# A change to a kernel

A Trainium2 kernel in raw Bass. Each change is traced through the code before it is run; then its result is given, and at the end why.

## The inputs

The reference program's inputs, by name, type and shape:

~~~text
x: float32 [2, 1024, 256]
cond_256: float32 [2, 64]
L0_cond_q_right: float32 [4, 64]
L0_cond_spectral_gate: float32 [1, 1, 1, 64]
L1_cond_Wq: float32 [256, 256]
L1_cond_Wk: float32 [256, 256]
L1_cond_Wv: float32 [256, 256]
L1_cond_Wo: float32 [256, 256]
L1_cond_g1w: float32 [256, 64]
L1_cond_g1b: float32 [256]
L1_cond_b1w: float32 [256, 64]
L1_cond_b1b: float32 [256]
L1_cond_g2w: float32 [256, 64]
L1_cond_g2b: float32 [256]
L1_cond_b2w: float32 [256, 64]
L1_cond_b2b: float32 [256]
L1_cond_gate_w: float32 [1024, 256]
L1_cond_hid_w: float32 [1024, 256]
L1_cond_out_w: float32 [256, 1024]
~~~

## The kernel

This version passes the check below. Parts that the changes do not touch are left out, as marked.

~~~python
import concourse.bass as bass
from concourse import mybir
from contextlib import ExitStack
P = 128
BATCH, SEQ, D = 2, 1024, 256
HEADS, DH = 16, 16
HIDDEN = 1024
QUAT = D // 4
DT = 64
TOK = BATCH * SEQ
NT = TOK // P
CT = 4
CW = CT * P
NCH = NT // CT
BCH = NCH // BATCH
KT = D // P
GH = 4
NG = BATCH * HEADS // GH
LT = SEQ // P
HALF = 512
NHALF = SEQ // HALF
HT_Q = HALF // P
VW = DH + 1
Q_PARTS = ((0, 3), (1, 2), (2, 1))
K_PARTS = (0, 1, 2, 0, 1, 0)
PROD_ROWS = DH * len(K_PARTS)
ALL_ROWS = PROD_ROWS + 3
SLOTS = 3
EB = 3
PR = 8
LEAD = 10
HT = HIDDEN // P
QEPS, NEPS = 1e-8, 1e-6
def build(nc, x, cond, q_right, gate, wq, wk, wv, wo, g1w, g1b, b1w, b1b, g2w, g2b, b2w, b2b,
          gate_w, hid_w, out_w, out):
    f32, f32r, bf16 = mybir.dt.float32, mybir.dt.float32r, mybir.dt.bfloat16
    ALU, ACT, AX = mybir.AluOpType, mybir.ActivationFunctionType, mybir.AxisListType
    ctx = ExitStack()
    with ctx:
        def sb(name, shape, dt, scope=None):
            return (scope or ctx).enter_context(nc.sbuf_tensor(name, shape, dt))
        def sem(name):
            return ctx.enter_context(nc.semaphore(name))
        ident = sb("ident", [P, P], f32)
        ident_bf = sb("ident_bf", [P, P], bf16)
        x1 = sb("x1", [P, NT, D], f32)
        attn = sb("attn", [P, NT, D], f32)
        wo_hi, wo_lo = (sb(f"wo_{s}", [P, KT, D], f32r) for s in ("hi", "lo"))
        gb = sb("gb", [P, BATCH, 8], f32)
        sumsq = sb("sumsq", [P, 2, NT], f32)
        ms = sb("ms", [P, 2, NT], f32)
        inv_rms = sb("inv_rms", [P, 2, NT], f32)
        neg_half = sb("neg_half", [P, CT], f32)
        qc = sb("qc", [P, 15], f32)
# ... lines 55 to 77 left out
        x_t = [sb(f"x_t{i}", [P, KT, CW], f32, scope_p) for i in range(2)]
        xs = [sb(f"xs{i}", [P, CT, D], f32, scope_p) for i in range(2)]
        xf = sb("xf", [P, KT, CW], f32, scope_p)
        xn_hi = [sb(f"xn_hi{i}", [P, KT, CW], f32r, scope_p) for i in range(2)]
        xn_lo = [sb(f"xn_lo{i}", [P, KT, CW], f32r, scope_p) for i in range(2)]
        qk_rest = [sb(f"qk_rest{i}", [P, CW], f32, scope_p) for i in range(3)]
        qk_parts = [sb(f"qk_parts{i}", [P, 3, CW], bf16, scope_p) for i in range(4)]
# ... lines 85 to 95 left out
        yn_f = sb("yn_f", [P, KT, CW], f32, scope_b)
        yn_hi = [sb(f"yn_hi{i}", [P, KT, CW], f32r, scope_b) for i in range(BCH)]
        yn_lo = [sb(f"yn_lo{i}", [P, KT, CW], f32r, scope_b) for i in range(BCH)]
        scope_b.close()
        yn_hi += [sb(f"yn_hi{i}", [P, KT, CW], f32r) for i in range(BCH, NCH)]
        yn_lo += [sb(f"yn_lo{i}", [P, KT, CW], f32r) for i in range(BCH, NCH)]
        silu_g = [sb(f"silu_g{i}", [P, CW], f32) for i in range(2)]
        h_f = [sb(f"h_f{i}", [P, CW], f32) for i in range(2)]
        h_hi = [sb(f"h_hi{i}", [P, CW], f32r) for i in range(3)]
        h_lo = [sb(f"h_lo{i}", [P, CW], f32r) for i in range(3)]
        psum = ctx.enter_context(nc.psum_tensor("psum", [P, 8, 512], f32))
        scr_qk = nc.dram_tensor("scr_qk", (2, 3, D, TOK), bf16, kind="Internal").ap()
        scr_max = nc.dram_tensor("scr_max", (NG * NHALF, 3, GH * HALF), bf16, kind="Internal").ap()
        plan, bank_total = {}, [0] * 8
        before = {}
        def plan_tile(key, bank):
            before[key] = bank_total[bank]
            bank_total[bank] += 1
            plan[key] = (len(plan), bank, bank_total[bank])
        def qkv(c):
            return [("QK", c, j) for j in range(4)] + [("V", c, pair) for pair in range(2)]
        NSTEP = NG * NHALF * LT
        UNITS = NG * GH * LT
        GU = GH * LT
        HU = GH * HT_Q
        T_AT = 4
        first_items = ([("max", u) for u in range(HU + T_AT)] + [("T", 0)]
                       + [("max", u) for u in range(HU + T_AT, HU + LEAD)])
        def unit(u):
            half, h, t = u % GU // HU, u % HU // HT_Q, u % HT_Q
            return u // GU, h, half * HT_Q + t
        half_done = NSTEP // BATCH
        placed = {half_done + d: item for d, item in (
            (3, ("a_T", 0, 0)), (5, ("a_T", 0, 1)), (7, ("WO", 0, 0)), (9, ("WO", 0, 1)),
            (11, ("a_T", 1, 0)), (13, ("a_T", 1, 1)), (15, ("WO", 1, 0)), (18, ("WO", 1, 1)),
            (20, ("y_T", 0, 0)), (22, ("y_T", 0, 1)), (30, ("y_T", 1, 0)), (32, ("y_T", 1, 1)))}
        fw_first = half_done + 40
        for r in range(6):
            placed[fw_first + 4 * r] = ("FW", 2 * r)
            placed[fw_first + 4 * r + 1] = ("FW", 2 * r + 1)
        fw_loads = {fw_first - 6: 0} | {fw_first + 4 * r - 2: r for r in range(1, 6)}
        square_steps = {half_done + 9: (0, 0), half_done + 11: (0, 1), half_done + 17: (1, 0), half_done + 20: (1, 1)}
        mean_steps = {half_done + 13: 0, half_done + 22: 1}
        scale_steps = {half_done + 15: 0, half_done + 25: 1}
        def max_items(step):
            items = []
            if step % LT == 1 and step > LT:
                items.append(("O", step // LT - 1))
            if step in placed:
                items.append(placed[step])
            first = HU + LEAD + 2 * step
            if first % HU == T_AT and first // HU - 1 < NG * NHALF:
                items.append(("T", first // HU - 1))
            items += [("max", u) for u in (first, first + 1) if u < UNITS]
            return items
        max_no = {}
        for item in first_items + [i for step in range(NSTEP + 2) for i in max_items(step)]:
            max_no[item] = len(max_no)
        prep = [("x_T", 0), ("W",), ("L0", 0), ("SC", 0), ("x_T", 1), ("L0", 1), ("SC", 1), ("xs_T", 0)]
        prep += [("x_T", 2), ("L0", 2), ("xs_T", 1)] + qkv(0)[:2] + [("SC", 2)] + qkv(0)[2:] + qkv(1)
        prep += [("switch",), ("xs_T", 2), ("x_T", 3), ("L0", 3), ("SC", 3)]
        tail, pending = qkv(2) + [("xs_T", 3)] + qkv(3), list(first_items)
        for i, what in enumerate(tail):
            prep.append(what)
            take = -(-len(pending) // (len(tail) - i))
            prep += [("item", it) for it in pending[:take]]
            pending = pending[take:]
        ring, width = [0], [8]
        plan_tile(("par",), 7)
        def plan_ring(key):
            plan_tile(key, 8 - width[0] + ring[0] % width[0])
            ring[0] += 1
        before_items = [0] * 8
        for step in prep:
            if step[0] == "switch":
                before_items = list(bank_total)
                width[0], ring[0] = 4, 0
            elif step[0] == "W":
                for i in range(4):
                    plan_ring(("W", i))
            elif step[0] in ("x_T", "L0", "xs_T"):
                for i in range(2):
                    plan_ring((*step, i))
            elif step[0] in ("QK", "V"):
                plan_ring(step)
        prep_total = list(bank_total)
        OUT_LAG = 2
        ffn_units = [(c, ht) for c in range(NCH) for ht in range(HT)]
        fin = ([("F", 0), ("a_T", 2, 0), ("a_T", 2, 1), ("F", 1), ("WO", 2, 0), ("WO", 2, 1), ("F", 2),
                ("a_T", 3, 0), ("a_T", 3, 1), ("SC", 2), ("F", 3), ("WO", 3, 0), ("WO", 3, 1), ("F", 4),
                ("y_T", 2, 0), ("y_T", 2, 1), ("F", 5), ("SC", 3), ("F", 6), ("y_T", 3, 0), ("y_T", 3, 1)]
               + [("F", n) for n in range(7, len(ffn_units) + OUT_LAG)])
        for step in fin:
            if step[0] == "F":
                n = step[1]
                if n < len(ffn_units):
                    plan_ring(("gate", n))
                    plan_ring(("hid", n))
                if n >= OUT_LAG and ffn_units[n - OUT_LAG][1] == HT - 1:
                    for tt in range(CT):
                        plan_tile(("out", ffn_units[n - OUT_LAG][0], tt), tt)
            elif step[0] != "SC":
                plan_ring(step)
        par_loaded = sem("par_loaded")
        cond_loaded = sem("cond_loaded")
# ... lines 201 to 213 left out
        ms_ready = sem("ms_ready")
        inv_ready = sem("inv_ready")
        xs_ready = sem("xs_ready")
        xn_hi_ready = sem("xn_hi_ready")
        xn_lo_ready = sem("xn_lo_ready")
        part1_ready = sem("part1_ready")
        part2_ready = sem("part2_ready")
# ... lines 221 to 244 left out
        def wait_filled(eng, *key):
            eng.wait_ge(tile_filled, plan[key][0] + 1)
        def wait_evacuated(eng, *key):
            eng.wait_ge(evacuated[plan[key][1]], plan[key][2])
        def wait_bank(eng, *key):
            if before[key]:
                eng.wait_ge(evacuated[plan[key][1]], before[key])
        def bank_of(*key):
            return psum[:, plan[key][1], :]
        def free_sem(*key):
            return evacuated[plan[key][1]]
        def max_slot(item):
            s = 2 * (max_no[item] % 2)
            return psum[:, s:s + 2, :]
        def e_bank(e):
            return psum[:, 4 + e % EB, :]
        O_BANK = psum[:, 7, :]
        def gb_col(b, norm, off, kt):
            i = 4 * norm + 2 * off + kt
            return gb[:, b, i:i + 1]
        def wait_h_used(eng, n):
            c, ht = ffn_units[n]
            if ht == HT - 1:
                wait_filled(eng, "out", c, CT - 1)
            else:
                eng.wait_ge(h_used, c * (HT - 1) + ht + 1)
        def wait_item(eng, *item):
            eng.wait_ge(max_used, max_no[item] + 1)
        def fw_dst(n, part):
            r, i = n // 2, n % 2
            if r < 4:
                w, half = r // 2, r % 2
                return (fw_hi, fw_lo)[part][:, w, i, half * 512:half * 512 + 512]
            ht = 4 * (r - 4) + 2 * i
            return (fo_hi, fo_lo)[part][:, ht:ht + 2, :].rearrange("p a d -> p (a d)")
        def wait_preparation(eng):
            wait_filled(eng, "V", NCH - 1, 1)
            eng.wait_ge(parts_ready, 4 * NCH)
            for j in range(4):
                eng.wait_ge(parts_saved[j], 16 * NCH)
        block = ctx.enter_context(nc.Block())
        @block.sync
        def _(sp):
# ... lines 288 to 295 left out
            def load_x(c):
                sp.dma_start(x_in[c % 2][:, :, :],
                             x[c // BCH, (c % BCH) * CW:(c % BCH + 1) * CW, :].rearrange("(t p) d -> p t d", p=P)
                             ).then_inc(x_loaded[c], 16)
            load_x(1)
# ... lines 301 to 308 left out
            def save_parts(c):
                for j in range(4):
                    sp.wait_ge(parts_ready, 4 * c + j + 1)
                    ch = (j % 2) * P
                    sp.dma_start(scr_qk[j // 2, :, ch:ch + P, c * CW:(c + 1) * CW].rearrange("a p t -> p a t"),
                                 qk_parts[j][:, :, :]).then_inc(parts_saved[j], 16)
            def load_stack(g):
# ... lines 316 to 318 left out
                for j in range(4):
                    sp.wait_ge(parts_saved[j], 16 * BCH * (b + 1))
                ch, tok = slice(hg * GH * DH, (hg + 1) * GH * DH), slice(b * SEQ, (b + 1) * SEQ)
                row = 0
# ... lines 323 to 332 left out
            def load_max(n):
                slot, half = n // NHALF % SLOTS, n % NHALF
                sp.wait_ge(max_used, max_no["T", n] + 1)
                sp.dma_start(scr_max[n].rearrange("a (q l) -> (a q) l", l=P), nmax_t[:, :]).then_inc(nmax_saved, 16)
                sp.wait_ge(nmax_saved, 16 * (n + 1))
                sp.dma_start(q_st[slot][PROD_ROWS:ALL_ROWS, :, half * HALF:(half + 1) * HALF],
                             scr_max[n].rearrange("a (h l) -> a h l", h=GH)
                             ).then_inc(max_loaded[NHALF * slot + half], 16)
            for c in range(2, NCH):
                wait_filled(sp, "x_T", c - 2, 1)
                load_x(c)
            for c in range(BCH):
                save_parts(c)
            load_stack(0)
            save_parts(BCH)
            load_stack(1)
            load_max(0)
            save_parts(BCH + 1)
            load_stack(2)
            for g in range(1, NG):
# ... lines 353 to 357 left out
            for c in range(NCH):
                for tt in range(CT):
                    wait_evacuated(sp, "out", c, tt)
                sp.dma_start(out[c // BCH, (c % BCH) * CW:(c % BCH + 1) * CW, :].rearrange("(t p) d -> p t d", p=P),
                             attn[:, c * CT:(c + 1) * CT, :]).then_inc(stored, 16)
            sp.wait_ge(stored, 16 * NCH)
        @block.gpsimd
        def _(pool):
# ... lines 366 to 379 left out
            def low_part(c):
                for kt in range(KT):
                    pool.wait_ge(xn_hi_ready, KT * c + kt + 1)
                    nc.gpsimd.tensor_tensor(xn_lo[c % 2][:, kt, :], xf[:, kt, :],
                                            xn_hi[c % 2][:, kt, :].bitcast(f32), ALU.subtract
                                            ).then_inc(xn_lo_ready, 1)
            def inverse_root(norm, c):
                pool.wait_ge(ms_ready, NCH * norm + c + 1)
                t = slice(c * CT, (c + 1) * CT)
                nc.gpsimd.tensor_tensor(inv_rms[:, norm, t], ms[:, norm, t], neg_half[:, :], ALU.pow
                                        ).then_inc(inv_ready, 1)
            def third_part(c, j):
                n = 4 * c + j
                pool.wait_ge(part2_ready, n + 1)
                nc.gpsimd.tensor_tensor(qk_parts[j][:, 2, :], qk_rest[n % 3][:, :], qk_parts[j][:, 1, :],
                                        ALU.subtract).then_inc(parts_ready, 1)
            def add_residuals(c):
                t = slice(c * CT, (c + 1) * CT)
                nc.gpsimd.tensor_tensor(x1[:, t, :], x1[:, t, :], attn[:, t, :], ALU.add).then_inc(x12_ready, 1)
            def low_part2(c, kt):
                pool.wait_ge(yn_hi_ready, KT * c + kt + 1)
                nc.gpsimd.tensor_tensor(yn_lo[c][:, kt, :], yn_f[:, kt, :], yn_hi[c][:, kt, :].bitcast(f32),
                                        ALU.subtract).then_inc(yn_lo_ready, 1)
            for step in prep:
                if step[0] == "SC":
                    inverse_root(0, step[1])
                elif step[0] == "xs_T" and step[1] >= BCH:
                    low_part(step[1])
                elif step[0] == "QK":
                    third_part(step[1], step[2])
            for c in range(BCH):
                inverse_root(1, c)
                for pair in range(2):
# ... lines 413 to 417 left out
            for step in fin:
                if step[0] == "SC":
                    inverse_root(1, step[1])
                elif step[0] == "WO" and step[2] == 1:
                    c = step[1]
                    for pair in range(2):
                        wait_evacuated(pool, "WO", c, pair)
                    add_residuals(c)
                elif step[0] == "y_T":
                    low_part2(step[1], step[2])
                elif step[0] == "F" and 1 <= step[1] <= len(ffn_units):
                    n = step[1] - 1
                    pool.wait_ge(h_hi_ready, n + 1)
                    nc.gpsimd.tensor_tensor(h_lo[n % 3][:, :], h_f[n % 2][:, :], h_hi[n % 3][:, :].bitcast(f32),
                                            ALU.subtract).then_inc(h_lo_ready, 1)
        @block.scalar
        def _(act):
# ... lines 435 to 437 left out
            def copy_x_t(c):
                for kt in range(KT):
                    wait_filled(act, "x_T", c, kt)
                    if c >= 2 and kt == 0:
                        wait_filled(act, "L0", c - 2, 1)
                    nc.scalar.activation(x_t[c % 2][:, kt, :], bank_of("x_T", c, kt), ACT.Copy
                                         ).then_inc(free_sem("x_T", c, kt), 1)
            def sum_squares(norm, t, src):
                n = norm * NT + t
                if n >= 2:
                    act.wait_ge(squares_done, n - 1)
                nc.scalar.activation(squares[:, n % 2, :], src, ACT.Square, accum_out=sumsq[:, norm, t:t + 1]
                                     ).then_inc(squares_done, 1)
            def copy_x1(c):
                for pair in range(2):
                    t = c * CT + 2 * pair
                    src = bank_of("L0", c, pair).rearrange("p (t d) -> p t d", t=2)
                    wait_filled(act, "L0", c, pair)
                    for i in range(2):
                        sum_squares(0, t + i, src[:, i, :])
                    nc.scalar.activation(x1[:, t:t + 2, :], src, ACT.Copy).then_inc(free_sem("L0", c, pair), 1)
            def norm_affine(norm, c, kt):
                b = c // BCH
                key = ("y_T" if norm else "xs_T", c, kt)
                act.wait_ge(gb_ready, 1)
                if c:
                    act.wait_ge(yn_lo_ready if norm else xn_lo_ready, KT * (c - 1) + kt + 1)
                wait_filled(act, *key)
                nc.scalar.activation((yn_f if norm else xf)[:, kt, :], bank_of(*key), ACT.Identity,
                                     scale=gb_col(b, norm, 0, kt), bias=gb_col(b, norm, 1, kt)
                                     ).then_inc(free_sem(*key), 1)
            def part1(c, j):
                wait_filled(act, "QK", c, j)
                if c:
                    act.wait_ge(parts_saved[j], 16 * c)
                nc.scalar.activation(qk_parts[j][:, 0, :], bank_of("QK", c, j), ACT.Copy,
                                     scale=DH ** -0.5 if j < 2 else 1.0).then_inc(part1_ready, 1)
            def part2(n):
                c, j = n // 4, n % 4
                wait_evacuated(act, "QK", c, j)
                nc.scalar.activation(qk_parts[j][:, 1, :], qk_rest[n % 3][:, :], ACT.Copy).then_inc(part2_ready, 1)
            for step in prep:
                what, rest = step[0], step[1:]
                if what == "x_T":
                    copy_x_t(*rest)
                elif what == "W":
                    for i in range(4):
                        wait_filled(act, "W", i)
                        dst = w_hi[:, i, :, :] if i < 3 else wo_hi[:, :, :]
                        nc.scalar.activation(dst, bank_of("W", i).rearrange("p (k d) -> p k d", k=KT), ACT.Copy
                                             ).then_inc(w_hi_ready, 1)
                elif what == "L0":
                    copy_x1(*rest)
                elif what == "xs_T":
                    for kt in range(KT):
                        norm_affine(0, *rest, kt)
                elif what == "QK":
                    part1(*rest)
                    if rest[1]:
                        part2(4 * rest[0] + rest[1] - 1)
                elif what == "V":
                    c, pair = rest
                    if pair == 0:
                        part2(4 * c + 3)
                    if c == 0:
                        act.wait_ge(consts_ready, 4)
                    t = c * CT + 2 * pair
                    wait_filled(act, "V", c, pair)
                    nc.scalar.activation(v_sb[:, t:t + 2, :, 0:DH],
                                         bank_of("V", c, pair).rearrange("p (t h d) -> p t h d", t=2, d=DH),
                                         ACT.Copy).then_inc(free_sem("V", c, pair), 1)
            wait_preparation(act)
            for s in range(NSTEP + 1):
                if s < NSTEP:
                    for h in range(GH):
                        e = GH * s + h
                        act.wait_ge(scores_filled, e + 1)
                        if s >= PR // GH and h == 0:
                            act.wait_ge(pv_done, s - PR // GH + 1)
                        nc.scalar.activation(prob[e % PR][:, :], e_bank(e), ACT.Exp).then_inc(exp_done, 1)
                if s and s % LT == 0:
                    o = s // LT - 1
                    act.wait_ge(pv_done, s)
                    if o:
                        act.wait_ge(max_filled, max_no["O", o - 1] + 1)
                    nc.scalar.activation(ot[:, :], O_BANK, ACT.Copy).then_inc(o_copied, 1)
                if s in square_steps:
                    c, pair = square_steps[s]
                    wait_item(act, "WO", c, pair)
                    for i in range(2):
                        sum_squares(1, c * CT + 2 * pair + i, attn[:, c * CT + 2 * pair + i, :])
                if s in fw_loads:
                    r = fw_loads[s]
                    if r:
                        act.wait_ge(max_filled, max_no["FW", 2 * r - 1] + 1)
                    if r < 4:
                        src = (gate_w, hid_w)[r // 2][(r % 2) * 512:(r % 2 + 1) * 512, :]
                        act.dma_start(f_raw[:, :, :], src.rearrange("(t p) d -> p t d", p=P)).then_inc(f_loaded, 16)
                    else:
                        act.dma_start(f_raw[:, :, :].rearrange("p a d -> p (a d)").rearrange("p (t n) -> p t n", t=KT),
                                      out_w[:, (r - 4) * 512:(r - 3) * 512].rearrange("(t p) n -> p t n", p=P)
                                      ).then_inc(f_loaded, 16)
            def high_hidden(n):
                wait_evacuated(act, "hid", n)
                if n >= 3:
                    wait_h_used(act, n - 3)
                nc.scalar.activation(h_hi[n % 3][:, :], h_f[n % 2][:, :], ACT.Copy).then_inc(h_hi_ready, 1)
            for step in fin:
                what, rest = step[0], step[1:]
                if what == "a_T":
                    c, kt = rest
                    wait_filled(act, "a_T", c, kt)
                    nc.scalar.activation(at_hi[:, kt, :], bank_of("a_T", c, kt), ACT.Copy).then_inc(at_hi_ready, 1)
                elif what == "WO":
                    c, pair = rest
# ... lines 553 to 555 left out
                elif what == "y_T":
                    norm_affine(1, *rest)
                elif what == "F":
                    n = rest[0]
# ... lines 560 to 568 left out
        def _(dve):
            steps = [0]
            def link(ins):
                steps[0] += 1
                ins.then_inc(vector_step, 1)
                dve.wait_ge(vector_step, steps[0])
# ... lines 575 to 587 left out
            for j, row in enumerate(signed):
                part = slice(QUAT * (j % 2), QUAT * (j % 2) + QUAT)
                for k, i in enumerate(row):
                    last = nc.vector.tensor_copy(right[part, j // 2, k:k + 1], small[part, 12 + i:13 + i])
            link(last)
            tmp = small[:, 32:40].rearrange("p (t k) -> p t k", t=KT)
            cross = small[:, 40:48].rearrange("p (t k) -> p t k", t=KT)
            def r(k):
                return right[:, :, k:k + 1]
            for k, (a, b, op) in enumerate(((1, 2, ALU.add), (3, 2, ALU.subtract), (1, 3, ALU.subtract),
                                            (2, 1, ALU.subtract))):
                last = nc.vector.tensor_tensor(tmp[:, :, k:k + 1], r(a), r(b), op)
            link(last)
            nc.vector.scalar_tensor_tensor(out=cross[:, :, 0:1], in0=tmp[:, :, 0:1], scalar=-1.0, in1=r(3),
                                           op0=ALU.mult, op1=ALU.subtract)
            link(nc.vector.tensor_tensor(cross[:, :, 1:4], tmp[:, :, 1:4], r(0).to_broadcast([P, KT, 3]), ALU.add))
            link(nc.vector.tensor_scalar(small[:, 48:56], small[:, 40:48], small[:, 21:22], None, ALU.mult))
# ... lines 605 to 610 left out
            for kt in range(KT):
                diag = rot[:, kt, kt * P:(kt + 1) * P]
                last = nc.vector.tensor_tensor(diag, diag, ident[:, :], ALU.add)
            last.then_inc(rot_ready, 1)
            dve.wait_ge(cond_loaded, 16 * 5)
            for b in range(BATCH):
                link(nc.vector.tensor_tensor(gprod[:, :, :], gw[:, :, :],
                                             cond_bc[:, b:b + 1, :].to_broadcast([P, 8, DT]), ALU.mult))
                link(nc.vector.reduce_sum(gb[:, b, :], gprod[:, :, :], AX.X))
                last = nc.vector.tensor_tensor(gb[:, b, :], gb[:, b, :], qc[:, 7:15], ALU.add)
            last.then_inc(gb_ready, 1)
            def mean_squares(norm, c):
                t = slice(c * CT, (c + 1) * CT)
                nc.vector.tensor_scalar(ms[:, norm, t], sumsq[:, norm, t], 1.0 / D, NEPS, ALU.mult, ALU.add
                                        ).then_inc(ms_ready, 1)
            def scale_tokens(norm, c, src, dst, ready):
                dve.wait_ge(inv_ready, NCH * norm + c + 1)
                for i in range(CT):
                    n = c * CT + i
                    last = nc.vector.tensor_scalar(dst[:, i, :], src[:, n, :], inv_rms[:, norm, n:n + 1], None,
                                                   ALU.mult)
                last.then_inc(ready, 1)
            def item_of_max_slot(item):
                what, n = item[0], item[1]
                slot = max_slot(item)
                dve.wait_ge(max_filled, max_no[item] + 1)
                if what == "max":
# ... lines 638 to 640 left out
                    if n % HU == HU - 1:
                        all_max = nmax[:, b, :, :].rearrange("p h t -> p (h t)")
                        dve.wait_ge(max_used, max_no[item] + 1)
                        link(nc.vector.tensor_copy(nmax_parts[:, 0, :], all_max))
                        link(nc.vector.tensor_tensor(nmax_rest[:, :], all_max, nmax_parts[:, 0, :], ALU.subtract))
                        link(nc.vector.tensor_copy(nmax_parts[:, 1, :], nmax_rest[:, :]))
                        nc.vector.tensor_tensor(nmax_parts[:, 2, :], nmax_rest[:, :], nmax_parts[:, 1, :],
                                                ALU.subtract).then_inc(nmax_split, 1)
                elif what == "T":
                    if n:
# ... lines 651 to 653 left out
                    o = slot[:, 0, :].rearrange("p (t h d) -> p t h d", t=CT, h=GH)
                    g, half = n // NHALF, n % NHALF
                    b, hg = g // (NG // BATCH), g % (NG // BATCH)
                    t = b * LT + half * CT
                    if n:
                        wait_item(dve, "O", n - 1)
                    link(nc.vector.reciprocal(rsum[:, :, :, :], o[:, :, :, DH:VW]))
                    nc.vector.tensor_tensor(
                        attn[:, t:t + CT, hg * GH * DH:(hg + 1) * GH * DH].rearrange("p t (h d) -> p t h d", d=DH),
                        o[:, :, :, 0:DH], rsum[:, :, :, :].to_broadcast([P, CT, GH, DH]), ALU.mult
                    ).then_inc(max_used, 1)
                elif what == "a_T":
                    kt = item[2]
                    link(nc.vector.tensor_copy(at_hi[:, kt, :], slot[:, 0, :]))
                    nc.vector.tensor_tensor(at_lo[:, kt, :], slot[:, 0, :], at_hi[:, kt, :].bitcast(f32), ALU.subtract
                                            ).then_inc(max_used, 1)
                elif what == "FW":
                    link(nc.vector.tensor_copy(fw_dst(n, 0), slot[:, 0, :]))
                    nc.vector.tensor_tensor(fw_dst(n, 1), slot[:, 0, :], fw_dst(n, 0).bitcast(f32), ALU.subtract
                                            ).then_inc(max_used, 1)
                elif what == "WO":
                    t = n * CT + 2 * item[2]
                    nc.vector.tensor_tensor(attn[:, t:t + 2, :], slot[:, 0, :].rearrange("p (t d) -> p t d", t=2),
                                            x1[:, t:t + 2, :], ALU.add).then_inc(max_used, 1)
                else:
                    kt = item[2]
                    if n:
                        dve.wait_ge(yn_lo_ready, KT * (n - 1) + kt + 1)
                    nc.vector.tensor_scalar(yn_f[:, kt, :], slot[:, 0, :], gb_col(n // BCH, 1, 0, kt),
                                            gb_col(n // BCH, 1, 1, kt), ALU.mult, ALU.add).then_inc(max_used, 1)
                    wait_item(dve, *item)
                    nc.vector.tensor_copy(yn_hi[n][:, kt, :], yn_f[:, kt, :]).then_inc(yn_hi_ready, 1)
            for step in prep:
                what, rest = step[0], step[1:]
                if what == "W":
                    for i in range(4):
                        dve.wait_ge(w_hi_ready, i + 1)
                        hi, lo = (w_hi[:, i, :, :], w_lo[:, i, :, :]) if i < 3 else (wo_hi[:, :, :], wo_lo[:, :, :])
                        nc.vector.tensor_tensor(lo, bank_of("W", i).rearrange("p (k d) -> p k d", k=KT),
                                                hi.bitcast(f32), ALU.subtract).then_inc(free_sem("W", i), 1)
                elif what == "SC":
                    c = rest[0]
                    for pair in range(2):
                        wait_evacuated(dve, "L0", c, pair)
                    mean_squares(0, c)
                    if c >= 2:
                        wait_filled(dve, "xs_T", c - 2, 1)
                    scale_tokens(0, c, x1, xs[c % 2], xs_ready)
                elif what == "xs_T":
                    c = rest[0]
                    if c >= 2:
                        wait_filled(dve, "V", c - 2, 1)
                    for kt in range(KT):
                        wait_evacuated(dve, "xs_T", c, kt)
                        nc.vector.tensor_copy(xn_hi[c % 2][:, kt, :], xf[:, kt, :]).then_inc(xn_hi_ready, 1)
                        if c < BCH:
                            dve.wait_ge(xn_hi_ready, KT * c + kt + 1)
                            nc.vector.tensor_tensor(xn_lo[c % 2][:, kt, :], xf[:, kt, :],
                                                    xn_hi[c % 2][:, kt, :].bitcast(f32), ALU.subtract
                                                    ).then_inc(xn_lo_ready, 1)
                elif what == "QK":
                    c, j = rest
                    n = 4 * c + j
                    dve.wait_ge(part1_ready, n + 1)
                    if n >= 3:
                        dve.wait_ge(parts_ready, n - 2)
                    nc.vector.scalar_tensor_tensor(out=qk_rest[n % 3][:, :], in0=bank_of("QK", c, j),
                                                   scalar=DH ** -0.5 if j < 2 else 1.0,
                                                   in1=qk_parts[j][:, 0, :], op0=ALU.mult, op1=ALU.subtract
                                                   ).then_inc(free_sem("QK", c, j), 1)
                elif what == "item":
                    item_of_max_slot(rest[0])
            if prep_total[7]:
                dve.wait_ge(evacuated[7], prep_total[7])
            nc.vector.memset(O_BANK, 0.0).then_inc(o_cleared, 1)
            wait_preparation(dve)
            for s in range(NSTEP + 2):
                for item in max_items(s):
                    item_of_max_slot(item)
                if s in mean_steps:
                    c = mean_steps[s]
                    dve.wait_ge(squares_done, NT + CT * (c + 1))
                    mean_squares(1, c)
                if s in scale_steps:
                    scale_tokens(1, scale_steps[s], attn, xs2, ys_ready)
            for step in fin:
                what, rest = step[0], step[1:]
                if what == "a_T":
                    c, kt = rest
                    dve.wait_ge(at_hi_ready, KT * (c - BCH) + kt + 1)
                    nc.vector.tensor_tensor(at_lo[:, kt, :], bank_of("a_T", c, kt), at_hi[:, kt, :].bitcast(f32),
                                            ALU.subtract).then_inc(free_sem("a_T", c, kt), 1)
                    continue
                if what == "WO":
                    c, pair = rest
                    t = c * CT + 2 * pair
                    wait_filled(dve, "WO", c, pair)
                    nc.vector.tensor_tensor(attn[:, t:t + 2, :], bank_of("WO", c, pair).rearrange("p (t d) -> p t d", t=2),
                                            x1[:, t:t + 2, :], ALU.add).then_inc(free_sem("WO", c, pair), 1)
                    continue
                if what == "SC":
                    c = rest[0]
                    dve.wait_ge(squares_done, NT + CT * (c + 1))
                    mean_squares(1, c)
                    scale_tokens(1, c, attn, xs2, ys_ready)
                    continue
                if what == "y_T":
# ... lines 761 to 765 left out
                if n < len(ffn_units):
# ... lines 767 to 770 left out
                    nc.vector.tensor_tensor(h_f[n % 2][:, :], bank_of("hid", n), silu_g[n % 2][:, :], ALU.mult
                                            ).then_inc(free_sem("hid", n), 1)
                if n >= OUT_LAG and ffn_units[n - OUT_LAG][1] == HT - 1:
                    c = ffn_units[n - OUT_LAG][0]
                    dve.wait_ge(x12_ready, c + 1)
                    for tt in range(CT):
                        wait_filled(dve, "out", c, tt)
                        nc.vector.tensor_tensor(attn[:, c * CT + tt, :], bank_of("out", c, tt)[:, 0:D],
                                                x1[:, c * CT + tt, :], ALU.add).then_inc(free_sem("out", c, tt), 1)
        @block.tensor
        def _(pe):
            def blocks(dst, srcs):
                for i, src in enumerate(srcs):
                    last = nc.tensor.transpose(dst[:, i * P:(i + 1) * P], src, ident[:, :])
                return last
            def transposes(key, srcs):
                wait_bank(pe, *key)
                blocks(bank_of(*key), srcs).then_inc(tile_filled, 1)
            def a_blocks(c, kt):
                return [attn[:, c * CT + t, kt * P:(kt + 1) * P] for t in range(CT)]
            def y_blocks(kt):
                return [xs2[:, t, kt * P:(kt + 1) * P] for t in range(CT)]
            def project_out(dst, pair):
                for i in range(2):
                    t = slice((2 * pair + i) * P, (2 * pair + i + 1) * P)
                    last = split_product(dst[:, i * D:(i + 1) * D],
                                         [(at_hi[:, kt, t], at_lo[:, kt, t]) for kt in range(KT)],
                                         [(wo_hi[:, kt, :], wo_lo[:, kt, :]) for kt in range(KT)])
                return last
            def split_product(dst, stationary, moving, first=True, last=True):
                passes = [(s, m) for (sh, sl), (mh, ml) in zip(stationary, moving)
                          for s, m in ((sl, mh), (sh, ml), (sh, mh))]
                for i, (s, m) in enumerate(passes):
                    ins = nc.tensor.matmul(dst, s, m, start=first and i == 0, stop=last and i == len(passes) - 1)
                return ins
            pe.wait_ge(consts_ready, 1)
            pe.wait_ge(par_loaded, 16 * 10)
            nc.tensor.transpose(bank_of("par")[:, 0:15], par_rows[:, :], ident[0:15, 0:15]).then_inc(tile_filled, 1)
            def qkv_ready(c):
                if c == 0:
                    for i in range(3):
                        wait_evacuated(pe, "W", i)
                for kt in range(KT):
                    wait_evacuated(pe, "xs_T", c, kt)
                pe.wait_ge(xn_lo_ready, KT * (c + 1))
            def operands_loaded(g):
                pe.wait_ge(stack_loaded[g % SLOTS], 16 * 2 * len(K_PARTS) * (g // SLOTS + 1))
            def do_item(item):
                what, n = item[0], item[1]
                slot = max_slot(item)
                if max_no[item] >= 2:
                    pe.wait_ge(max_used, max_no[item] - 1)
                else:
                    for i in range(4):
                        pe.wait_ge(evacuated[i], before_items[i])
                    pe.wait_ge(consts_ready, 3)
                if what == "max":
# ... lines 828 to 830 left out
                    for half in range(SEQ // 512):
                        last = nc.tensor.matmul(slot[:, half, :], q_st[g % SLOTS][0:PROD_ROWS, h, lt * P:(lt + 1) * P],
                                                k_st[g % SLOTS][0:PROD_ROWS, h, half * 512:(half + 1) * 512],
                                                start=True, stop=True)
                elif what == "T":
                    pe.wait_ge(nmax_split, n + 1)
                    last = nc.tensor.transpose(slot[0:3 * HU, 0, 0:P // 2].bitcast(bf16),
                                               nmax_parts[:, :, :].rearrange("p a q -> p (a q)"), ident_bf[:, :])
                elif what == "O":
                    pe.wait_ge(o_copied, n + 1)
                    last = blocks(slot[:, 0, :], [ot[:, t * P:(t + 1) * P] for t in range(CT)])
                elif what == "a_T":
                    last = blocks(slot[:, 0, :], a_blocks(n, item[2]))
                elif what == "WO":
                    wait_item(pe, "a_T", n, 1)
                    last = project_out(slot[:, 0, :], item[2])
                elif what == "y_T":
                    pe.wait_ge(ys_ready, n + 1)
                    last = blocks(slot[:, 0, :], y_blocks(item[2]))
                else:
                    r, i = n // 2, n % 2
                    pe.wait_ge(f_loaded, 16 * (r + 1))
                    if r < 4:
                        srcs = [f_raw[:, t, i * P:(i + 1) * P] for t in range(CT)]
                    else:
                        raw = f_raw[:, :, :].rearrange("p a d -> p (a d)").rearrange("p (t n) -> p t n", t=KT)
                        srcs = [raw[:, t, (2 * i + a) * P:(2 * i + a + 1) * P] for a in range(2) for t in range(KT)]
                    last = blocks(slot[:, 0, :], srcs)
                last.then_inc(max_filled, 1)
            def scores(s, h):
                g, half, kt = s // (NHALF * LT), s // LT % NHALF, s % LT
                e = GH * s + h
                if e >= EB:
                    pe.wait_ge(exp_done, e - EB + 1)
                if s % LT == 0 and h == 0:
                    pe.wait_ge(max_loaded[NHALF * (g % SLOTS) + half], 16 * (g // SLOTS + 1))
                nc.tensor.matmul(e_bank(e), k_st[g % SLOTS][0:ALL_ROWS, h, kt * P:(kt + 1) * P],
                                 q_st[g % SLOTS][0:ALL_ROWS, h, half * HALF:(half + 1) * HALF],
                                 start=True, stop=True).then_inc(scores_filled, 1)
            def values(s):
# ... lines 871 to 873 left out
                if kt == 0:
                    if s:
                        pe.wait_ge(o_copied, s // LT)
                    else:
                        pe.wait_ge(o_cleared, 1)
                for h in range(GH):
                    last = nc.tensor.matmul(O_BANK[32 * h:32 * h + VW, :], v_sb[:, b * LT + kt, hg * GH + h, :],
                                            prob[(GH * s + h) % PR][:, :], start=kt == 0, stop=kt == LT - 1)
                last.then_inc(pv_done, 1)
            for step in prep:
                what, rest = step[0], step[1:]
                if what == "x_T":
                    c = rest[0]
                    pe.wait_ge(x_loaded[c], 16)
                    for kt in range(KT):
                        transposes(("x_T", c, kt), [x_in[c % 2][:, t, kt * P:(kt + 1) * P] for t in range(CT)])
                elif what == "W":
                    pe.wait_ge(w_loaded, 16 * 4)
                    for i in range(4):
                        transposes(("W", i), [w_raw[:, i, t, kt * P:(kt + 1) * P]
                                              for kt in range(KT) for t in range(KT)])
                elif what == "L0":
                    c = rest[0]
                    if c == 0:
                        pe.wait_ge(rot_ready, 1)
                    for kt in range(KT):
                        wait_evacuated(pe, "x_T", c, kt)
                    for pair in range(2):
                        wait_bank(pe, "L0", c, pair)
                        for i in range(2):
                            t = 2 * pair + i
                            for kt in range(KT):
                                last = nc.tensor.matmul(bank_of("L0", c, pair)[:, i * D:(i + 1) * D],
                                                        x_t[c % 2][:, kt, t * P:(t + 1) * P], rot[:, kt, :],
                                                        start=kt == 0, stop=kt == KT - 1)
                        last.then_inc(tile_filled, 1)
                elif what == "xs_T":
                    c = rest[0]
                    pe.wait_ge(xs_ready, c + 1)
                    for kt in range(KT):
                        transposes(("xs_T", c, kt), [xs[c % 2][:, t, kt * P:(kt + 1) * P] for t in range(CT)])
# ... lines 915 to 924 left out
                elif what == "V":
# ... lines 926 to 928 left out
                    for i in range(2):
                        t = slice((2 * pair + i) * P, (2 * pair + i + 1) * P)
                        last = split_product(bank_of("V", c, pair)[:, i * D:(i + 1) * D],
                                             [(hi[:, kt, t], lo[:, kt, t]) for kt in range(KT)],
                                             [(w_hi[:, 2, kt, :], w_lo[:, 2, kt, :]) for kt in range(KT)])
                    last.then_inc(tile_filled, 1)
                elif what == "item":
                    do_item(rest[0])
# ... lines 937 to 1000 left out
NAMES = ["x", "cond_256", "L0_cond_q_right", "L0_cond_spectral_gate", "L1_cond_Wq", "L1_cond_Wk", "L1_cond_Wv",
         "L1_cond_Wo", "L1_cond_g1w", "L1_cond_g1b", "L1_cond_b1w", "L1_cond_b1b", "L1_cond_g2w", "L1_cond_g2b",
         "L1_cond_b2w", "L1_cond_b2b", "L1_cond_gate_w", "L1_cond_hid_w", "L1_cond_out_w"]
def kernel(**inputs):
# ... lines 1005 to 1010 left out
    for name in NAMES:
        a = _np.ascontiguousarray(inputs[name])
        arrays[f"in_{name}"] = a
        args.append(nc.dram_tensor(f"in_{name}", a.shape, _mybir.dt.from_np(a.dtype), kind="ExternalInput").ap())
    args.append(nc.dram_tensor("out_x", (BATCH, SEQ, D), _mybir.dt.float32, kind="ExternalOutput").ap())
# ... lines 1016 to 1019 left out
~~~

## The check

Each version is built for the chip and then run in the instruction-level simulator with its race detector on. The run must end, and the outputs must be finite and agree with the reference within bounds. A version can fail by a data race, a semaphore race, a deadlock, NaN or inf, wrong values, a read of memory that it has not written, or a refusal by the build. The simulator fills memory that was never written with NaN and refuses most reads of bytes that still belong to an earlier tile.

## Change 1, to the kernel above

~~~diff
--- before.py
+++ after.py
@@ -488,9 +488,25 @@
                                              ).then_inc(w_hi_ready, 1)
                 elif what == "L0":
                     copy_x1(*rest)
+                elif what == "SC" and rest[0] >= BCH:
+                    c = rest[0]
+                    act.wait_ge(inv_ready, c + 1)
+                    wait_filled(act, "xs_T", c - 2, 1)
+                    for i in range(CT):
+                        n = c * CT + i
+                        last = nc.scalar.activation(xs[c % 2][:, i, :], x1[:, n, :], ACT.Copy,
+                                                    scale=inv_rms[:, 0, n:n + 1])
+                    last.then_inc(xs_ready, 1)
                 elif what == "xs_T":
+                    c = rest[0]
                     for kt in range(KT):
-                        norm_affine(0, *rest, kt)
+                        norm_affine(0, c, kt)
+                    if c >= BCH:
+                        wait_filled(act, "V", c - 2, 1)
+                        for kt in range(KT):
+                            wait_evacuated(act, "xs_T", c, kt)
+                            nc.scalar.activation(xn_hi[c % 2][:, kt, :], xf[:, kt, :], ACT.Copy
+                                                 ).then_inc(xn_hi_ready, 1)
                 elif what == "QK":
                     part1(*rest)
                     if rest[1]:
@@ -696,21 +712,17 @@
                     for pair in range(2):
                         wait_evacuated(dve, "L0", c, pair)
                     mean_squares(0, c)
-                    if c >= 2:
-                        wait_filled(dve, "xs_T", c - 2, 1)
-                    scale_tokens(0, c, x1, xs[c % 2], xs_ready)
+                    if c < BCH:
+                        scale_tokens(0, c, x1, xs[c % 2], xs_ready)
                 elif what == "xs_T":
                     c = rest[0]
-                    if c >= 2:
-                        wait_filled(dve, "V", c - 2, 1)
-                    for kt in range(KT):
+                    for kt in range(KT if c < BCH else 0):
                         wait_evacuated(dve, "xs_T", c, kt)
                         nc.vector.tensor_copy(xn_hi[c % 2][:, kt, :], xf[:, kt, :]).then_inc(xn_hi_ready, 1)
-                        if c < BCH:
-                            dve.wait_ge(xn_hi_ready, KT * c + kt + 1)
-                            nc.vector.tensor_tensor(xn_lo[c % 2][:, kt, :], xf[:, kt, :],
-                                                    xn_hi[c % 2][:, kt, :].bitcast(f32), ALU.subtract
-                                                    ).then_inc(xn_lo_ready, 1)
+                        dve.wait_ge(xn_hi_ready, KT * c + kt + 1)
+                        nc.vector.tensor_tensor(xn_lo[c % 2][:, kt, :], xf[:, kt, :],
+                                                xn_hi[c % 2][:, kt, :].bitcast(f32), ALU.subtract
+                                                ).then_inc(xn_lo_ready, 1)
                 elif what == "QK":
                     c, j = rest
                     n = 4 * c + j
~~~

### Trace

1. Hunks, in order.
 - Scalar, new "SC" branch for `rest[0] >= BCH`: waits `inv_ready` and a filled `xs_T` tile, then writes `xs[c % 2]` from `x1` and `inv_rms`; increments `xs_ready`.
 - Scalar, "xs_T": after the two `norm_affine` calls it also writes `xn_hi[c % 2]` from `xf` for c >= BCH; increments `xn_hi_ready`.
 - Vector, "SC": keeps `mean_squares`, drops `wait_filled(dve, "xs_T", c - 2, 1)`, and calls `scale_tokens` only for c < BCH.
 - Vector, "xs_T": drops the `V` wait; its loop is empty for c >= BCH; the `xn_lo` subtract loses its guard.

2. Constants. NT = 2048 // 128 = 16, CT = 4, NCH = 4, BATCH = 2, so BCH = 2 and KT = 2. The moved work is that of c = 2 and c = 3.
 The `prep` order is: x_T 0, W, L0 0, SC 0, x_T 1, L0 1, SC 1, xs_T 0, x_T 2, L0 2, xs_T 1, QK(0,0), QK(0,1), SC 2, QK(0,2), QK(0,3), V(0,0), V(0,1), then qkv(1), switch, xs_T 2, x_T 3, L0 3, SC 3, and the tail.
 SC 2 therefore sits between QK(0,1) and QK(0,2). Pool, ACT, the vector and PE all walk this list.

3. New operands. An ACT Copy with `scale=inv_rms[:, 0, n:n + 1]` takes a [128,1] pointer scale, which the Trainium skill's ScalarE page allows as a per-partition operand. Sources and destinations are SBUF. `xn_hi` is f32r written by ACT Copy, as `w_hi` is. Shapes: `xs[..][:, i, :]` and `x1[:, n, :]` are both [128, 256]; `xn_hi[..][:, kt, :]` and `xf[:, kt, :]` are both [128, 512]. No refusal shows in this.

4. Data of the new scaling, c = 2. Does ACT read `x1` tokens 8 to 11 before its own earlier copy has finished? `act.wait_ge(inv_ready, 3)` follows pool's `inverse_root(0, 2)`, which waits `ms_ready >= 3`, which follows the vector's `wait_evacuated(dve, "L0", 2, pair)`; those increments come from the x1 copies. The chain orders `x1`, `sumsq`, `ms` and `inv_rms`. The overwrite of `xs[0]` is guarded by `wait_filled(act, "xs_T", 0, 1)`, the wait dropped from the vector. No data hazard here.

5. Can that `inv_ready` wait be met? Values at SC 2: `c + 1 = 3`. `inverse_root` increments once per call, so the third increment is `inverse_root(0, 2)`.
 Pool's list up to there: SC 0 gives 1, SC 1 gives 2, xs_T 0 and 1 are skipped (`step[1] >= BCH`), then QK(0,0) calls `third_part(0, 0)`, QK(0,1) calls `third_part(0, 1)`, and only then SC 2.
 `third_part(0, 1)` has n = 1 and begins with `pool.wait_ge(part2_ready, n + 1)`, that is 2. Pool's instruction stream stands at this wait before the `pow` of chunk 2.

6. Who raises `part2_ready` to 2? Only `part2(n)` on ACT, once per call.
 ACT at QK(0,0): `part1(0, 0)`; `rest[1]` is 0, so no `part2`.
 ACT at QK(0,1): `part1(0, 1)`, then `part2(4 * 0 + 1 - 1)` = `part2(0)`; the count becomes 1.
 ACT at SC 2: the new branch, `act.wait_ge(inv_ready, 3)`.
 ACT at QK(0,2): `part1(0, 2)`, then `part2(1)`; the count would become 2.
 So `part2(1)` stands behind the new wait in ACT's stream. ACT waits for pool's third `inv_ready`; pool waits for ACT's second `part2_ready`. Each lies behind the other's wait.

7. Could something else break the circle? Other `inv_ready` increments would be that of SC 3, later in pool's own list, and norm 1 calls, which pool issues after the whole `prep` loop. Lines 366 to 379 of pool and some others are left out, but the printed `scale_tokens` wait of `NCH * norm + c + 1` counts one increment per `inverse_root` from zero; an extra one would let the vector read unfinished roots. The engine's stream is in order: ScalarE and GpSimd queues are strict FIFO by the Trainium skill's PSUM page, and a wait on the stream holds what follows it. Nothing reorders `part2(1)` ahead.

8. Why did this circle not exist before? The wait for `inv_ready >= 3` was the vector's, in `scale_tokens(0, 2)`. At that point the vector had already done QK(0,0) and QK(0,1), so `wait_evacuated(act, "QK", 0, 1)` in `part2(1)` was met. ACT had no SC step, reached QK(0,2), and `part1(0, 2)` needs only PE's fill; then `part2(1)` released pool. The lag of one tile in `part2` was harmless there.

9. Are the earlier waits all met, so that the standstill is reached? Chunks 0 and 1 go through the old vector branch: `scale_tokens(0, 0)` needs `inv_ready >= 1`, `scale_tokens(0, 1)` needs 2, both issued by pool before any `third_part`. `xn_lo` for c = 0, 1 stays on the vector, with its `xn_hi_ready` wait. ACT's `norm_affine(0, 1, kt)` needs `xn_lo_ready >= kt + 1`, produced by the vector at xs_T 0. PE fills QK(0,0) and QK(0,1) after `xn_lo_ready >= 2`. ACT thus reaches SC 2 with `inv_ready` at 2 and `part2_ready` at 1.

10. What do the others do then? The vector finishes `mean_squares(0, 2)` and goes to QK(0,2), where `part1_ready >= 3` is never met, since ACT's `part1(0, 2)` is behind SC 2. PE continues until a bank is not evacuated or xs_T 2 wants `xs_ready >= 3`. All stop.

11. SC 3, for comparison. By then ACT has done `part2(7)` at V(1,0), so pool can pass `third_part(1, 3)`; it next meets xs_T 2, whose `low_part(2)` waits `xn_hi_ready >= 5` and 6, both issued by ACT at xs_T 2 before SC 3. That place alone would run through.

12. The two semaphores that gain a second producer. `xs_ready`: ACT's third increment comes after ACT's `wait_filled` on xs_T 1, which PE fills only after `xs_ready >= 2`; ordered. `xn_hi_ready`: ACT's fifth comes after `norm_affine(0, 2, 0)`, whose wait `xn_lo_ready >= 3` and, for kt = 1, 4 follows the vector's four increments; ordered.

13. Second hunk, data. `xf` is written by ACT and read by ACT: `wait_evacuated(act, "xs_T", c, kt)` waits for the write's completion. `xn_hi[0]` is overwritten only after `wait_filled(act, "V", 0, 1)`, past PE's reads of chunk 0. Chunk 3's `norm_affine` waits `xn_lo_ready >= 5 + kt`, and pool's subtract of chunk 2 follows ACT's copy of it, so `xf` is free.

14. Weighing. The data and semaphore orders of the moved work close. The circle of steps 5 and 6 does not depend on timing: it is in the two streams' orders and comes at the first new wait, SC 2. The forecast is a deadlock during preparation, with ACT at `act.wait_ge(inv_ready, 3)` and pool at `pool.wait_ge(part2_ready, 2)`.

Verdict before the run: it deadlocks (chance of passing: 2 in 100).

### Result

The version deadlocked.

~~~text
DeadlockException: Deadlock detected!
simulate(): machine quiescent with 53 timeline(s) still parked — deadlock:
  core 0 I-2293: parked on SemWait { wait: SyncWait { sync_type: semaphore, id: 130, ant_name: Some("part1_ready"), wait_mode: sem_ge_imm, wait_value: Some(3), wait_reg: None }, receive_overhead_ns: 7 }
  core 0 I-350: parked on SemWait { wait: SyncWait { sync_type: semaphore, id: 131, ant_name: Some("part2_ready"), wait_mode: sem_ge_imm, wait_value: Some(2), wait_reg: None }, receive_overhead_ns: 35 }
  core 0 I-3617: parked on SemWait { wait: SyncWait { sync_type: semaphore, id: 116, ant_name: Some("evacuated6"), wait_mode: sem_ge_imm, wait_value: Some(3), wait_reg: None }, receive_overhead_ns: 29 }
[cut]
~~~

## Trying a fix

Steps 5 and 6 found it: the printed `part2_ready` wait for 2 is pool's, and `part1_ready` for 3 is the vector's (step 10). The message is cut before ACT's line. SC 2 must stand where no `part2` is owed; before QK(0,0) none is.

~~~diff
--- before.py
+++ after.py
@@ -153,5 +153,5 @@
             max_no[item] = len(max_no)
         prep = [("x_T", 0), ("W",), ("L0", 0), ("SC", 0), ("x_T", 1), ("L0", 1), ("SC", 1), ("xs_T", 0)]
-        prep += [("x_T", 2), ("L0", 2), ("xs_T", 1)] + qkv(0)[:2] + [("SC", 2)] + qkv(0)[2:] + qkv(1)
+        prep += [("x_T", 2), ("L0", 2), ("xs_T", 1), ("SC", 2)] + qkv(0) + qkv(1)
         prep += [("switch",), ("xs_T", 2), ("x_T", 3), ("L0", 3), ("SC", 3)]
         tail, pending = qkv(2) + [("xs_T", 3)] + qkv(3), list(first_items)
~~~

Pool now issues the third `pow` before any `third_part`, and its `ms_ready` input needs only L0 2, which ACT has evacuated. ACT still follows xs_T 1, so the order of `xs_ready` increments holds. SC plans no bank, so ring counts stay. The risk is a second fault in the moved work of chunks 2 and 3 that the standstill hid, perhaps through a left-out line; the printed waits close there, so a pass is likely. Chance of passing: 88 in 100.

The patched version passed the check.

The run confirms that moving SC 2 ends the standstill and that the moved work of chunks 2 and 3 passes; the patched version was not run on a chip. "needs only L0 2" is too narrow: the vector issues the third `ms_ready` behind its xs_T 1 waits too. The patch cures the fault. It gives up SC 2's place among the QK tiles: ACT scales before `part1(0, 0)`. Between V(0,0) and V(0,1) would also serve.

## Why change 1 failed

The rule comes from the order of the instruction streams: a wait holds all that its engine issues later, so the awaited increment may need none of it. Before the change the root's wait was the vector's, so ACT could go on to the `part2` call that it makes one tile late.

A chip would hang too: the waits are the program's own, and the Trainium skill's PSUM page gives ACT and GpSimd strict FIFO queues.

The trace in hindsight. Steps 5 and 6 decided it. Step 10's account of PE stopping at an unevacuated bank fits the `evacuated6` wait for 3, likely PE's for V(1,0): by the ring, bank 6 held L0(0,0), x_T(2,0) and QK(0,2), and the last is not evacuated. The clean results of steps 11 to 13 for SC 3, `xs_ready`, `xn_hi_ready` and `xf` agree with the patched version, which keeps that code and passes. Step 7 leaned on the printed count for pool's left-out lines, and the deadlock bears it out.

To carry over. When a wait moves to another engine, list what that engine still issues behind the wait at that place in a shared step list, and follow whether the awaited increment needs any of it, including work deliberately run one tile late.
